# A change to a kernel

A Trainium2 kernel in raw Bass. Each change is traced through the code before it is run; then its result is given, and at the end why.

## The inputs

From the reference program:

~~~python
kernel_name = 'mk_prb_d4_jaxref_r8_2caa55'
~~~

The reference program's inputs, by name, type and shape:

~~~text
L0_attn_x: float32 [1, 2048, 128]
L0_attn_ln_g: float32 [128]
L0_attn_ln_b: float32 [128]
L0_attn_W_in: float32 [128, 512]
L0_attn_conv_w: float32 [256, 4]
L0_attn_conv_b: float32 [256]
L0_attn_W_x: float32 [256, 40]
L0_attn_W_dt: float32 [8, 256]
L0_attn_b_dt: float32 [256]
L0_attn_A_log: float32 [256, 16]
L0_attn_Dskip: float32 [256]
L0_attn_W_out: float32 [256, 128]
L0_ffn_w_gate: float32 [352, 128]
L0_ffn_w_up: float32 [352, 128]
L0_ffn_w_down: float32 [128, 352]
L1_attn_Wq: float32 [128, 128]
L1_attn_bq: float32 [128]
L1_attn_Wk: float32 [128, 128]
L1_attn_bk: float32 [128]
L1_attn_Wv: float32 [128, 128]
L1_attn_bv: float32 [128]
L1_attn_Wa: float32 [128, 1]
L1_attn_ba: float32 [1]
L1_attn_Wb: float32 [128, 1]
L1_attn_bb: float32 [1]
L1_attn_Wg: float32 [128, 128]
L1_attn_bg: float32 [128]
L1_attn_Wo: float32 [128, 128]
L1_attn_bo: float32 [128]
L1_ffn_router_w: float32 [8, 128]
L1_ffn_W1: float32 [8, 128, 512]
L1_ffn_b1: float32 [8, 512]
L1_ffn_W2: float32 [8, 512, 128]
L1_ffn_b2: float32 [8, 128]
L2_attn_Wq: float32 [128, 128]
L2_attn_bq: float32 [128]
L2_attn_Wk: float32 [128, 128]
L2_attn_bk: float32 [128]
L2_attn_Wv: float32 [128, 128]
L2_attn_bv: float32 [128]
L2_ffn_w_gate: int32 [384, 128]
L2_ffn_w_up: int32 [384, 128]
L2_ffn_w_down: int32 [128, 384]
L3_attn_Wq: float32 [128, 128]
L3_attn_bq: float32 [128]
L3_attn_Wk: float32 [128, 128]
L3_attn_bk: float32 [128]
L3_attn_Wv: float32 [128, 128]
L3_attn_bv: float32 [128]
L3_attn_Wo: float32 [128, 128]
L3_attn_bo: float32 [128]
L3_attn_m: float32 [16]
L3_ffn_w_gate: int32 [384, 128]
L3_ffn_w_up: int32 [384, 128]
L3_ffn_w_down: int32 [128, 384]
~~~

## The kernel

This version passes the check below. Parts that the changes do not touch are left out, as marked.

~~~python
import numpy as np
import concourse.bass as bass
from concourse import mybir
# ... lines 4 to 9 stand in the diff
ACT = mybir.ActivationFunctionType
AX = mybir.AxisListType
P = 128
T = 2048
TILES = T // P
BLK = 512
NBLK = T // BLK
TPB = BLK // P
LN_EPS = 1e-5
class Phase:
# ... lines 20 to 27 left out
    def sb(self, name, shape, dt=F32):
        return self.stack.enter_context(self.nc.sbuf_tensor(f"{self.name}_{name}", shape, dt))
    def sem(self, name):
        handle = self.nc.alloc_semaphore(f"{self.name}_{name}")
        Phase.semaphores.append(handle)
        return handle
# ... lines 34 to 39 left out
def blk(b):
    return bass.ts(b, BLK)
# ... lines 42 to 47 stand in the diff
        self.raw = ph.sb("raw", [P, len(layers), 3, HT, P], I32)
        self.wf = ph.sb("wf", [P, len(layers), 3, HT, P])
        self.loaded, self.cast, self.turned, self.copied = (ph.sem(n) for n in ("w_loaded", "w_cast", "w_turned", "w_copied"))
    def sync(self, sp):
        for n, layer in enumerate(self.layers):
            for i, w in enumerate(("w_gate", "w_up")):
                sp.dma_start(self.raw[:, n, i, :, :], self.W[f"L{layer}_ffn_{w}"].rearrange("(f p) d -> p f d", p=P)).then_inc(self.loaded, 16)
            sp.dma_start(self.raw[:, n, 2, :, :], self.W[f"L{layer}_ffn_w_down"].rearrange("p (f d) -> p f d", f=HT)).then_inc(self.loaded, 16)
    def scalar_cast(self, act):
        act.wait_ge(self.loaded, 48 * len(self.layers))
        self.nc.scalar.activation(self.wf[:, :, :, :, :], self.raw[:, :, :, :, :], ACT.Copy).then_inc(self.cast, 1)
    def tensor(self, pe, n):
        pe.wait_ge(self.cast, 1)
        if n >= len(self.banks):
            pe.wait_ge(self.copied, n - len(self.banks) + 1)
        for f in range(HT):
            last = self.nc.tensor.transpose(self.banks[n % len(self.banks)][:, bass.ts(f, P)], self.wf[:, n // 3, n % 3, f, :], self.S.ident[:, :])
        last.then_inc(self.turned, 1)
    def scalar(self, act, n):
# ... lines 67 to 73 stand in the diff
FT0 = 3
Q16 = 16
# ... lines 76 to 79 left out
def fp4_scale(nc, dve, src, tmp, steps, ready, n):
    amax, scale, inv, a, c = tmp
    wide = lambda v: v.unsqueeze(2).broadcast_to(list(src.shape))
    for i, make in enumerate((
            lambda: nc.vector.tensor_reduce(amax, src, AX.X, ALU.max, apply_absolute_value=True),
            lambda: nc.vector.tensor_scalar(scale, amax, 1.0 / 6.0, 1e-12, ALU.mult, ALU.max),
            lambda: nc.vector.reciprocal(inv, scale),
# ... lines 87 to 91 left out
def fp4_round(nc, pool, tmp, steps, ready, n):
    amax, scale, inv, a, c = tmp
    nc.gpsimd.tensor_tensor(a, a, c, ALU.add).then_inc(steps, 1)
    pool.wait_ge(steps, 2 * n + 1)
    nc.gpsimd.tensor_tensor(a, a, c, ALU.subtract).then_inc(steps, 1)
    pool.wait_ge(steps, 2 * n + 2)
    nc.gpsimd.tensor_tensor(a, a, scale.unsqueeze(2).broadcast_to(list(a.shape)), ALU.mult).then_inc(ready, 1)
def layer0_phases(nc, S, W):
    with Phase(nc, "l0") as big:
# ... lines 101 to 118 left out
        wdT = big.sb("wdT", [P, FT0, P])
# ... lines 120 to 126 left out
        zeroed, ln_loaded, cw_loaded, win_loaded, proj_loaded, ffn_loaded, rest_loaded = (
            big.sem(n) for n in ("zeroed", "ln_loaded", "cw_loaded", "win_loaded", "proj_loaded", "ffn_loaded", "rest_loaded"))
# ... lines 129 to 131 left out
        KIND = "DPDPTTPTTTPTTPTT" + (NBLK - 2) * "PTTPTTPTDTPTTPTT" + "PTTPTTPTDTPTTTTT"
# ... lines 133 to 136 left out
        with Phase(nc, "l0s") as ph:
            W2 = JT * BLK
# ... lines 139 to 142 left out
            b_all = ph.sb("b_all", [P, HRING * BLK + 16])
            c_wide = [v[:, 2 + at:2 + at + 2 * BLK].rearrange("p (s t) -> p s t", s=2)
                      for v in (c_rest, S.XF) for at in (0, 2 * BLK)]
            b_wide = [b_all[:, 2 + i * BLK:2 + (i + 1) * BLK] for i in range(HRING)]
# ... lines 147 to 156 left out
            xc = [ring[:, (RING + 2) * W2 + i * BLK:(RING + 2) * W2 + (i + 1) * BLK].rearrange("p (n q) -> p n q", q=Q16) for i in range(2)]
# ... lines 158 to 165 left out
            (stats_ready, moments_ready, sd_ready, norm_steps, v2_ready, sd2_ready, gains_ready, normed, normed2, turned, xm_ready,
             cw_wide, wins_ready) = (
                ph.sem(n) for n in ("stats_ready", "moments_ready", "sd_ready", "norm_steps", "v2_ready", "sd2_ready", "gains_ready", "normed",
                                    "normed2", "turned", "xm_ready", "cw_wide", "wins_ready"))
            (x_steps, x_scaled, x_round, xq_ready, w_steps, w_scaled, w_round, wq_ready, w_turned, w_copied) = (
                ph.sem(n) for n in ("x_steps", "x_scaled", "x_round", "xq_ready", "w_steps", "w_scaled", "w_round", "wq_ready", "w_turned", "w_copied"))
            (u_done, u_ready, z_done, z_ready, dbc_done, dbc_ready, dt_done, abs_ready, max_ready, ex_ready, q_ready, ln_ready, series, softened,
             dt_ready, dtu_ready, expd, negA_ready, diagD_ready) = (
                ph.sem(n) for n in ("u_done", "u_ready", "z_done", "z_ready", "dbc_done", "dbc_ready", "dt_done", "abs_ready", "max_ready",
                                    "ex_ready", "q_ready", "ln_ready", "series", "softened", "dt_ready", "dtu_ready", "expd", "negA_ready", "diagD_ready"))
            bc_stored = [ph.sem(f"bc_stored{b}") for b in range(NBLK)]
            decay = lambda n, j: S.bank[2 * (n % 2) + j]
            bank_b, bank_t, bank_y = S.bank[4], S.bank[5], S.bank[6:8]
            b_spread, bu_dve, bu_pool, decay_ready, h_ready, carried, hc_ready, y_added, gated = (
                ph.sem(n) for n in ("b_spread", "bu_dve", "bu_pool", "decay_ready", "h_ready", "carried", "hc_ready", "y_added", "gated"))
            last_ready, b_turned, b_kept, dtu_turned, dtu_kept, dtu_late, weighted, bu_turned = (
                ph.sem(n) for n in ("last_ready", "b_turned", "b_kept", "dtu_turned", "dtu_kept", "dtu_late", "weighted", "bu_turned"))
            b_loaded = [ph.sem(f"b_loaded{i}") for i in range(HRING)]
            c_loaded = [ph.sem(f"c_loaded{i}") for i in range(HRING)]
            block_of = lambda n: blk(n // DS)
            wide = lambda c: c.unsqueeze(1).broadcast_to([P, JT, BLK])
            with ph.block() as block:
                @block.sync
                def _(sp):
# ... lines 190 to 192 left out
                    def fetch(p):
# ... lines 194 to 198 left out
                        sp.dma_start(c_wide[at], bc_rows[s:s + 2, block_of(2 * p)].unsqueeze(0).broadcast_to([P, 2, BLK])).then_inc(c_loaded[at], 16)
                        for n in (2 * p, 2 * p + 1):
                            if KIND[n] == "P":
# ... lines 202 to 204 left out
                                sp.dma_start(b_wide[i % HRING], bc_rows[n % DS:n % DS + 1, block_of(n)].broadcast_to([P, BLK])).then_inc(b_loaded[i % HRING], 16)
# ... lines 206 to 383 left out
                def _(act):
# ... lines 385 to 396 left out
                    def mixer_in(b):
# ... lines 398 to 400 left out
                        nc.scalar.activation(XM[:, DC - 1 + b * BLK:DC - 1 + (b + 1) * BLK], S.bank[5][:, :], ACT.Identity,
                                             bias=b_col, scale=g_col).then_inc(xm_ready, 1)
                    def silu_u(b, j):
# ... lines 404 to 406 left out
                        nc.scalar.activation(UC[:, j, blk(b)], S.bank[j][:, :], ACT.Silu, bias=conv_b[j]).then_inc(u_ready, 1)
# ... lines 408 to 437 left out
                    def forget(n, j):
# ... lines 439 to 446 left out
                        dst = kept[number(n) % 2][:, j, :] if KIND[n] == "T" else decay(n, j)[:, :]
# ... lines 448 to 458 left out
                    def weight(n):
# ... lines 460 to 464 left out
                        for k in range(TPB):
                            last = nc.scalar.activation(buT[i % 2][:, k, :], dtuT[:, k, :], ACT.Identity,
                                                        scale=bT[:, n // DS * TPB + k, DR + n % DS:DR + n % DS + 1])
# ... lines 468 to 757 left out
        with Phase(nc, "l0f") as ph:
            UT = 2
            NU, UW, SETS = TILES // UT, UT * P, 3
            NQ = FF0 // Q16
            amax, scale, inv = ([ph.sb(f"{n}{i}", [P, UT, NQ]) for i in range(SETS)] for n in ("am", "sc", "in"))
            ha, hc_ = ([ph.sb(f"{n}{i}", [P, UT, NQ, Q16]) for i in range(SETS)] for n in ("ha", "hc"))
            xqT = DT[:, 0, :]
            sg = [ph.sb(f"sg{i}", [P, FF0]) for i in range(2 * UT)]
# ... lines 766 to 780 left out
            up_bank = lambda t: S.bank[2 + t % 4]
# ... lines 782 to 786 left out
            with ph.block() as block:
# ... lines 788 to 839 left out
                def _(pe):
# ... lines 841 to 857 left out
                    def turn(u):
# ... lines 859 to 862 left out
                        for f in range(FT0):
# ... lines 864 to 866 left out
                            dst = bank_co if f == 2 else bank_ab
# ... lines 868 to 939 left out
KVC = 2 * P + 2 + 8
NE, FFE = 8, 512
FE = FFE // P
# ... lines 943 to 952 left out
MIX_AT, TURN_AT, UNIT_AT = (5, 9, 13), (11, 15), (12, 14)
# ... lines 954 to 971 left out
def layer1_phases(nc, S, W):
    with Phase(nc, "l1") as big:
        KVA = big.sb("KVA", [P, CH, KVC])
        E = Experts(nc, S, big)
        col = lambda w: w.rearrange("(p a) -> p a", a=1)
        row = lambda w: w.rearrange("(a p) -> a p", a=1)
        with Phase(nc, "l1at") as att:
# ... lines 979 to 994 left out
            with Phase(nc, "l1m") as ph:
# ... lines 996 to 1002 left out
                hid = [piece(FE * BLK).rearrange("p (f c) -> p f c", f=FE) for i in range(2)]
# ... lines 1004 to 1019 left out
                wt, bwide = (prep[:, at:at + KVC] for at in (10 * BLK, 10 * BLK + KVC))
# ... lines 1021 to 1033 left out
                before = ph.sb("before", [P, P])
# ... lines 1035 to 1042 left out
                xcols = lambda b: S.XF[:, S.XPAD + b * BLK:S.XPAD + (b + 1) * BLK]
# ... lines 1044 to 1064 left out
                with ph.block() as block:
# ... lines 1066 to 1317 left out
                    def _(act):
# ... lines 1319 to 1329 left out
                        def decay(q):
# ... lines 1331 to 1333 left out
                            nc.scalar.activation(KT[q % 2], S.bank[0][:, :], ACT.Copy).then_inc(kt_ready, 1)
                            nc.scalar.activation(KBT[q % 2], S.bank[1][:, :], ACT.Copy).then_inc(kt_ready, 1)
# ... lines 1336 to 1342 left out
                            nc.scalar.activation(DEC[:, quads(q), :], DEC[:, quads(q), :], ACT.Exp, scale=-1.0).then_inc(dec_exp, 1)
# ... lines 1344 to 1347 left out
                        def copy_x(b):
                            act.wait_ge(x_turned, b + 1)
                            nc.scalar.activation(xcols(b), S.bank[4 + b % 2][:, :], ACT.Copy).then_inc(xf_ready, 1)
# ... lines 1351 to 1363 left out
                        for b in range(NBLK):
                            act.wait_ge(gate_done, b + 1)
# ... lines 1366 to 1371 left out
                        nc.scalar.activation(S.fade[:, :], S.msig[:, :], ACT.Exp, scale=-float(np.log(T))).then_inc(fade_ready, 1)
                        nc.scalar.activation(ab2[:, :, :], KVA[:, :, 2 * P:2 * P + 2], ACT.Abs).then_inc(ab_ready, 1)
                        act.wait_ge(ab_ready, 1)
                        nc.scalar.activation(ey2[:, :, :], ab2[:, :, :], ACT.Exp, scale=-1.0).then_inc(ey_ready, 1)
# ... lines 1376 to 1380 left out
                        nc.scalar.activation(probT[0:CH, :], bank_pt[0:CH, 0:P], ACT.Copy).then_inc(probT_ready, 1)
# ... lines 1382 to 1390 left out
                        for b in range(NBLK):
                            act.wait_ge(pr_done, b + 1)
                            nc.scalar.activation(prow[:, blk(b)], S.bank[b][:, :], ACT.Copy).then_inc(prow_ready, 1)
# ... lines 1394 to 1396 left out
                        nc.scalar.activation(rn[:, :], lss[:, :], ACT.Exp, scale=-0.5).then_inc(rn_ready, 1)
# ... lines 1398 to 1407 left out
                        nc.scalar.activation(gT[0:CH, :], bank_gt[0:CH, 0:P], ACT.Copy).then_inc(gT_ready, 1)
                        nc.scalar.activation(kdf[:, :], dif[:, :], ACT.Exp).then_inc(e_ready, 1)
                        scale_rows(1)
                        for j in range(CH):
# ... lines 1412 to 1417 left out
                            if 8 <= j < 12:
                                for t in range((j - 8) * TPB, (j - 7) * TPB):
                                    nc.scalar.activation(V[:, t, :], V[:, t, :], ACT.Copy, scale=beta[:, t:t + 1]).then_inc(v_ready, 1)
                        act.wait_ge(ranked, CH)
                        act.wait_ge(bg_ready, 1)
                        for t in range(CH):
                            last = nc.scalar.activation(KBG[:, t, :], K[:, t, :], ACT.Copy, scale=bg[:, t:t + 1])
                        last.then_inc(kbg_ready, 1)
                        for l in range(LEVELS):
                            for q in range(NBLK):
                                act.wait_ge(y_done, l * NBLK + q + 1)
                                nc.scalar.activation(flat(Y[:, q, :, :]), S.bank[2 * q][:, :], ACT.Copy).then_inc(y_ready, 1)
                        for q in range(NBLK):
                            act.wait_ge(w_done, q + 1)
                            nc.scalar.activation(flat(NWT[:, quads(q), :]), S.bank[2 * q + 1][:, :], ACT.Copy, scale=-1.0).then_inc(w_ready, 1)
                    @block.vector
                    def _(dve):
# ... lines 1435 to 1486 left out
                        for h in range(2):
# ... lines 1488 to 1500 left out
                            if h == 0:
# ... lines 1502 to 1504 left out
                                nc.vector.tensor_copy(bwide, S.bank[6][:, 0:KVC]).then_inc(bwide_ready, 1)
# ... lines 1506 to 1514 left out
                        for t in range(CH):
                            dve.wait_ge(kv_done, t + 1)
                            nc.vector.tensor_tensor(KVA[:, t, :], S.bank[t % 4][:, 0:KVC], bwide, ALU.add).then_inc(biased, 1)
                        dve.wait_ge(biased, CH)
                        step(nc.vector.tensor_reduce(mx[:, :], LG, AX.X, ALU.max))
                        nc.vector.tensor_tensor(sh, LG, eight(mx[:, :]), ALU.subtract).then_inc(sh_ready, 1)
# ... lines 1521 to 1540 left out
                        nc.vector.tensor_tensor(la2[:, :, :], mn2[:, :, :], ln2[:, :, :], ALU.subtract).then_inc(la_ready, 1)
# ... lines 1542 to 1544 left out
                        nc.vector.tensor_tensor(dif[:, :], bank_g[:, CH:2 * CH], g[:, :], ALU.subtract).then_inc(dif_ready, 1)
# ... lines 1546 to 1548 left out
                        for j in range(CH):
                            compare(j)
                            if j in (0, 11, 15):
                                zero.vector_out(dve, (0, 11, 15).index(j))
# ... lines 1553 to 1570 left out
                        for l in range(LEVELS):
                            for q in range(NBLK):
                                dve.wait_ge(z_done, l * NBLK + q + 1)
                                if l < LEVELS - 1:
                                    nc.vector.tensor_tensor(flat(TD[:, quads(q), :]), flat(TD[:, quads(q), :]), S.bank[2 * q + 1][:, :], ALU.subtract).then_inc(t_new, 1)
                                nc.vector.tensor_tensor(flat(TT[:, quads(q), :]), flat(TT[:, quads(q), :]), S.bank[2 * q][:, :],
                                                        ALU.subtract).then_inc(t_new, 1 if l < LEVELS - 1 else 2)
            clear_semaphores(nc, lasting)
            with Phase(nc, "l1s") as ph:
# ... lines 1580 to 1583 left out
                UT = [ph.sb(f"UT{i}", [P, P]) for i in range(2)]
# ... lines 1585 to 1598 left out
                hid = [work[:, i * HT * BLK:(i + 1) * HT * BLK].rearrange("p (f c) -> p f c", f=HT) for i in range(2)]
                wall = E.wall[:, :, :, :].rearrange("p e i f -> p (e i f)")
                at = 0
                def piece(n):
# ... lines 1603 to 1611 stand in the diff
                qk = [qk0, flat(KD[:, :, :])[:, 0:2 * BLK].rearrange("p (k d) -> p k d", k=TPB)]
                kvT, m2, heads, ss, nrm, rn3 = (KD[:, 8 + i, :] for i in range(6))
                qhT = QT
                qT = [piece(GW * QW) for i in range(2)]
                kT = [piece(GW * QW + 2 * REACH) for i in range(2)]
                v = [piece(GW * P).rearrange("p (j d) -> p j d", d=P) for i in range(2)]
# ... lines 1618 to 1623 stand in the diff
                (x_turned, xg_act, xg_dve, h_done, h_act, h_dve, y_done, ys_ready) = (
                    ph.sem(n) for n in ("x_turned", "xg_act", "xg_dve", "h_done", "h_act", "h_dve", "y_done", "ys_ready"))
                identb_made, qg_ready = (ph.sem(n) for n in ("identb_made", "qg_ready"))
                gathered = [ph.sem(f"gathered{b}") for b in range(NBLK)]
# ... lines 1628 to 1633 stand in the diff
                                        "ex_ready", "tot_ready", "rtot_ready", "pr_ready", "pr_turned", "pT_ready", "lo_done", "lo_ready"))
                gate_done, up_done, silu_done, hid_done, down_done, stored = (
                    ph.sem(n) for n in ("gate_done", "up_done", "silu_done", "hid_done", "down_done", "stored"))
                (late_loaded, heads_made, qkv_done, biased, squared, summed, rooted, clipped, rn_ready, unit, bo_added, q_turned, qhT_ready, kv_done,
                 kvT_ready, m2_done, m2_ready, o3_done, finished, written) = (
                    ph.sem(n) for n in ("late_loaded", "heads_made", "qkv_done", "biased", "squared", "summed", "rooted", "clipped", "rn_ready", "unit",
                                        "bo_added", "q_turned", "qhT_ready", "kv_done", "kvT_ready", "m2_done", "m2_ready", "o3_done", "finished", "written"))
                GX = -(-SLOTS // BLK)
                wide = lambda q: min(BLK, SLOTS - q * BLK)
# ... lines 1643 to 1646 left out
                NF = 2 * NBLK * HT
                gate_bank = [S.bank[i] for i in (6, 6, 2, 0, 2)] + [S.bank[0] for n in range(5, NF)]
                up_bank = [S.bank[i] for i in (7, 7, 3, 1, 7)] + [S.bank[1 + (n + 1) % 2] for n in range(5, NF)]
                out_bank, bank_t, bank_kv = S.bank[3], S.bank[4:6], S.bank[6]
                weights = lambda b: S.ffn[2 + b // NBLK]
                rows = lambda b: slice(b % NBLK * TPB, (b % NBLK + 1) * TPB)
                tokens = lambda b: range(b % NBLK * TPB, (b % NBLK + 1) * TPB)
                xcols = lambda b: S.XF[:, S.XPAD + b % NBLK * BLK:S.XPAD + (b % NBLK + 1) * BLK]
                with ph.block() as block:
                    @block.sync
                    def _(sp):
# ... lines 1658 to 1667 left out
                        for i, n in enumerate("qkv"):
                            sp.dma_start(wqkv3[:, i, :], W["L3_attn_W" + n]).then_inc(late_loaded, 16)
                            sp.dma_start(bwide[:, bass.ts(i, P)], row(W["L3_attn_b" + n]).broadcast_to([P, P])).then_inc(late_loaded, 16)
                        sp.dma_start(wo3[:, :], W["L3_attn_Wo"]).then_inc(late_loaded, 16)
                        sp.dma_start(bow[:, :], row(W["L3_attn_bo"]).broadcast_to([P, P])).then_inc(late_loaded, 16)
# ... lines 1673 to 1677 left out
                    def _(pool):
                        def fetch(b):
                            for t in range(b * TPB, (b + 1) * TPB):
                                nc.gpsimd.indirect_dma_start(out=S.XNT[:, t, :], out_offset=None, in_=S.gy,
                                                             in_offset=bass.IndirectOffsetOnAxis(ap=S.slot[:, t:t + 1], axis=0)).then_inc(gathered[b], 16)
# ... lines 1683 to 1688 stand in the diff
                            pool.wait_ge(root_steps, b + 1)
                            nc.gpsimd.tensor_tensor(rstd[:, rows(b)], var[:, rows(b)], power[:, :], ALU.pow).then_inc(rstd_ready, 1)
# ... lines 1691 to 1704 left out
                        root(1)
# ... lines 1706 to 1713 stand in the diff
                        def scale(b):
# ... lines 1715 to 1725 left out
                        for n, (base, cm, st) in enumerate(((0, 1, -HD), (HD - 1, -1, HD))):
                            pool.wait_ge(heads_made, n + 1)
# ... lines 1728 to 1742 stand in the diff
                    def _(pe):
# ... lines 1744 to 1814 left out
                        def mixed(b):
# ... lines 1816 to 1821 left out
                            elif b == 2:
                                pe.wait_ge(hid_done, 1)
                            else:
                                pe.wait_ge(silu_done, 2)
# ... lines 1826 to 1828 left out
                        def turn(b):
# ... lines 1830 to 1832 left out
                            elif b == 1:
                                pe.wait_ge(hid_done, 2)
                            else:
                                pe.wait_ge(xf_ready, b)
                            if b == NBLK:
                                pe.wait_ge(hid_done, HT + 2)
# ... lines 1839 to 1841 left out
                        def project(g):
                            q0, nw = GROUPS[g][0], len(GROUPS[g])
                            nq, k0 = nw * QW, S.XPAD + GROUPS[g][0] - REACH
                            pe.wait_ge(xf_ready, min(g + 1, NBLK))
                            if g == 0:
# ... lines 1847 to 1849 left out
                                pe.wait_ge(silu_done, HT)
# ... lines 1851 to 1861 left out
                        def scores(g):
                            nw = len(GROUPS[g])
                            bank = bank_s[g % 2]
                            if g == 0:
                                pe.wait_ge(identb_made, 1)
                                pe.wait_ge(hid_done, HT)
# ... lines 1868 to 1900 left out
                                last = nc.tensor.matmul(bank_o[:, bass.ts(j, QW)], v[g % 2][:, j, :], pT[:, bass.ts(j, QW)], start=True, stop=True)
                            last.then_inc(lo_done, 1)
# ... lines 1903 to 1909 stand in the diff
                                pe.wait_ge(silu_done, 1)
                            elif n == 2:
# ... lines 1912 to 1915 left out
                                pe.wait_ge(v_ready, NG)
                            elif n == 5:
# ... lines 1918 to 1924 stand in the diff
                                pe.wait_ge(ss_new, CH - 1)
                            elif n == 3:
                                pe.wait_ge(k_ready, NG)
                            elif n == 4:
# ... lines 1929 to 1935 stand in the diff
                                pe.wait_ge(lowered, NG)
                            else:
# ... lines 1938 to 1942 left out
                            for f in range(HT):
                                pe.wait_ge(hid_done, b * HT + f + 1)
                                for k in range(TPB):
                                    last = nc.tensor.matmul(out_bank[:, bass.ts(k, P)], hid[b % 2][:, f, bass.ts(k, P)], wdT[:, f, :],
                                                            start=(b >= NBLK and f == 0 and k == 0), stop=(f == HT - 1 and k == TPB - 1 and not mixed_rows))
# ... lines 1948 to 1951 left out
                        def heads_project(b):
                            pe.wait_ge(xf_ready, NBLK + b + 1)
# ... lines 1954 to 1959 left out
                            for k in range(TPB):
# ... lines 1961 to 1964 left out
                                nc.tensor.matmul(bank_t[k % 2][:, 0:3 * P], S.XF[:, c:c + P], flat(wqkv3[:, :, :]), start=True, stop=True).then_inc(qkv_done, 1)
# ... lines 1966 to 1985 left out
                        def units(b):
                            for f in range(HT):
                                gate_up(b * HT + f)
# ... lines 1989 to 1999 left out
                        for c in range(BEFORE, CH):
# ... lines 2001 to 2007 left out
                            if c in MIX_AT:
                                mixed(MIX_AT.index(c))
                            if c in TURN_AT:
                                turn(TURN_AT.index(c))
                            if c in UNIT_AT:
                                gate_up(UNIT_AT.index(c))
# ... lines 2014 to 2022 left out
                        for g in range(NG):
# ... lines 2024 to 2026 left out
                            else:
                                gate_up(HT + g + 2 - NG)
# ... lines 2029 to 2033 left out
                        gate_up(HT + 2)
# ... lines 2035 to 2047 left out
                        nc.tensor.matmul(bank_x[:, 0:P], kvT, wo3[:, :], start=True, stop=True).then_inc(m2_done, 1)
# ... lines 2049 to 2055 left out
                    def _(act):
                        def carry(c):
                            r = c % 2
                            act.wait_ge(u_done, c + 1)
                            nc.scalar.activation(U[r][:, :], S.bank[0][:, 0:P], ACT.Copy).then_inc(u_ready, 1)
# ... lines 2061 to 2063 left out
                            nc.scalar.activation(UT[r][:, :], S.bank[1][:, 0:P], ACT.Copy).then_inc(ut_ready, 1)
                        def experts():
                            for q in range(0, GX, 2):
                                act.wait_ge(x_turned, q + 1)
                                nc.scalar.activation(XG[:, q * BLK:q * BLK + wide(q)], S.bank[q][:, 0:wide(q)], ACT.Copy).then_inc(xg_act, 1)
# ... lines 2069 to 2073 left out
                                    nc.scalar.activation(hidx[e % 2][:, f, :], S.bank[f][:, 0:CAP], ACT.Relu,
                                                         bias=E.b1[:, e * FE + f:e * FE + f + 1]).then_inc(h_act, 1)
# ... lines 2076 to 2086 stand in the diff
                            act.wait_ge(q_done, g + 1)
                            if g >= 2:
# ... lines 2089 to 2092 left out
                        def values(g):
# ... lines 2094 to 2097 left out
                            nc.scalar.activation(v[g % 2][:, 0:nw, :], bank_v[:, 0:nw * P].rearrange("p (j d) -> p j d", d=P), ACT.Copy).then_inc(v_ready, 1)
                        def exponents(g):
                            nw = len(GROUPS[g])
                            act.wait_ge(lowered, g + 1)
                            nc.scalar.activation(ex[g % 2][:, 0:nw, :], ex[g % 2][:, 0:nw, :], ACT.Exp, scale=SCALE).then_inc(ex_ready, 1)
                        def copy_rows(g):
# ... lines 2104 to 2107 left out
                            nc.scalar.activation(pT[:, 0:nq], bank_p[:, 0:nq], ACT.Copy).then_inc(pT_ready, 1)
# ... lines 2109 to 2118 left out
                        for c in range(BEFORE, CH):
                            carry(c)
                            if c in TURN_AT:
                                copy_x(TURN_AT.index(c))
                            if c in UNIT_AT:
                                silu(UNIT_AT.index(c))
                        silu(2)
                        act.wait_ge(loaded, 16 * 7)
                        queries_keys(0)
                        values(0)
                        exponents(0)
                        queries_keys(1)
                        values(1)
                        copy_x(2)
                        for g in range(NG):
                            copy_rows(g)
                            if g + 1 < NG:
                                exponents(g + 1)
# ... lines 2137 to 2143 left out
                        def heads_queries(b):
                            act.wait_ge(q_turned, b + 1)
                            nc.scalar.activation(qhT[:, blk(b)], bank_t[0][:, :], ACT.Copy).then_inc(qhT_ready, 1)
# ... lines 2147 to 2153 left out
                            nc.scalar.activation(nrm, ss, ACT.Sqrt).then_inc(rooted, 1)
                        def silus(b):
                            for f in range(HT):
                                silu(b * HT + f)
                        silus(1)
                        silus(2)
                        for b in range(NBLK):
                            copy_x(NBLK + b)
                            heads_squares(b)
                            silus(b + 3)
                            heads_root(b)
                            if b:
                                heads_queries(b - 1)
# ... lines 2167 to 2169 left out
                        nc.scalar.activation(m2, bank_x[:, 0:P], ACT.Copy).then_inc(m2_ready, 1)
                    @block.vector
                    def _(dve):
# ... lines 2173 to 2188 left out
                        def experts():
                            for q in range(1, GX, 2):
                                dve.wait_ge(x_turned, q + 1)
                                nc.vector.tensor_copy(XG[:, q * BLK:q * BLK + wide(q)], S.bank[q][:, 0:wide(q)]).then_inc(xg_dve, 1)
# ... lines 2193 to 2225 left out
                        def normalise(b):
                            dve.wait_ge(rstd_ready, b + 1)
                            for t in tokens(b):
                                last = nc.vector.tensor_scalar(S.XNT[:, t, :], S.X[:, t, :], mv[:, t, 0:1], rstd[:, t:t + 1], ALU.subtract, ALU.mult)
                            last.then_inc(normed, 1)
                        def hidden(n):
                            b, f = divmod(n, HT)
                            dve.wait_ge(up_done, n + 1)
# ... lines 2234 to 2240 stand in the diff
                            s = bank_s[g % 2][0:QW, 0:nw * P].rearrange("p (j d) -> p j d", d=P)
                            nc.vector.tensor_reduce(mx[:, g % 2, 0:nw], s, AX.X, ALU.max).then_inc(mx_ready, 1)
# ... lines 2243 to 2245 left out
                            nc.vector.tensor_tensor(ex[g % 2][:, 0:nw, :], s, mx[:, g % 2, 0:nw].unsqueeze(2).broadcast_to([QW, nw, P]),
                                                    ALU.subtract).then_inc(lowered, 1)
# ... lines 2248 to 2264 left out
                        def heads_bias(b, ks):
                            if b >= 2:
                                dve.wait_ge(kv_done, b - 1)
                            for k in ks:
                                dve.wait_ge(qkv_done, b * TPB + k + 1)
                                nc.vector.tensor_tensor(qkv[b % 2][:, k, :], bank_t[k % 2][:, 0:3 * P], bwide[:, :], ALU.add).then_inc(biased, 1)
# ... lines 2271 to 2291 left out
                        for c in range(BEFORE, CH):
# ... lines 2293 to 2298 left out
                            if c in HID_AT:
                                hidden(HID_AT.index(c))
                            if c in SUM_AT:
                                moments(SUM_AT.index(c))
                            if c in NORM_AT:
                                normalise(NORM_AT.index(c))
# ... lines 2305 to 2317 left out
                        for n in range(HT, 2 * HT):
# ... lines 2319 to 2321 left out
                        hidden(2 * HT)
                        hidden(2 * HT + 1)
                        normalise(NBLK)
                        hidden(2 * HT + 2)
                        for b in range(NBLK):
                            n = (b + 3) * HT
# ... lines 2328 to 2345 left out
                        for n in range((2 * NBLK - 1) * HT, 2 * NBLK * HT):
# ... lines 2347 to 2354 left out
class Experts:
    def __init__(self, nc, S, big):
        self.w0 = big.sb("w0", [P, 2, FFE])
# ... lines 2358 to 2363 left out
        self.zero_loaded, self.rows_loaded, self.masked, self.added, self.b2_ready = (
            big.sem(n) for n in ("zero_loaded", "rows_loaded", "masked", "added", "b2_ready"))
        self.w_loaded = [big.sem(f"w_loaded{e}") for e in range(NE)]
        self.scattered = big.sem("scattered")
        self.stored = big.sem("stored")
        self.stores = 2 * 16 * (NE - 1)
    def both(self, e):
        return self.wall[:, e - 1, :, :] if e else self.w0[:, :, :]
# ... lines 2372 to 2395 left out
class ExpertZero:
    def __init__(self, nc, S, E, ph, hid, up_bank, out_bank):
        self.nc, self.S, self.E, self.hid, self.up_bank, self.out_bank = nc, S, E, hid, up_bank, out_bank
        self.h_done, self.h_ready, self.y_done, self.y_ready = (ph.sem(n) for n in ("zh_done", "zh_ready", "zy_done", "zy_ready"))
    def tensor_up(self, pe, j):
        b, f = divmod(j, FE)
        at = self.S.XPAD + b * BLK
        if j >= 2:
            pe.wait_ge(self.h_ready, j - 1)
        self.nc.tensor.matmul(self.up_bank[j % 2][:, :], self.E.up(0)[:, bass.ts(f, P)], self.S.XF[:, at:at + BLK],
                              start=True, stop=True).then_inc(self.h_done, 1)
    def tensor_out(self, pe, t):
# ... lines 2408 to 2412 left out
        for f in range(FE):
            last = self.nc.tensor.matmul(out, self.hid[b % 2][:, f, bass.ts(k, P)], self.E.down(0)[:, f, :], start=(f == 0), stop=(f == FE - 1))
        last.then_inc(self.y_done, 1)
    def scalar_up(self, act, j):
# ... lines 2417 to 2420 left out
        self.nc.scalar.activation(self.hid[b % 2][:, f, :], self.up_bank[j % 2][:, :], ACT.Relu, bias=self.E.b1[:, f:f + 1]).then_inc(self.h_ready, 1)
# ... lines 2422 to 2430 left out
def program(nc, W, out):
    S = Shared()
    Phase.semaphores = []
    with Phase(nc, "all") as ph:
        S.bank = [ph.stack.enter_context(nc.psum_tensor(f"bank{i}", [P, 512], F32)) for i in range(8)]
        S.XPAD = 2
        S.chained = CHAINED
        S.X = ph.sb("X", [P, TILES, P])
        S.XNT = ph.sb("XNT", [P, TILES, P])
        S.TMPT = ph.sb("TMPT", [P, TILES, P])
        S.XF = ph.sb("XF", [P, T + 2 * S.XPAD])
        S.OUTF = ph.sb("OUTF", [P, T])
        S.ident = ph.sb("ident", [P, P])
# ... lines 2444 to 2450 stand in the diff
        S.out = out.rearrange("a (n p) d -> p (a n) d", p=P)
        S.gy = nc.dram_tensor("gy", (SLOTS + T, P), F32, kind="Internal").ap()
        S.x_loaded = [ph.sem(f"x_loaded{b}") for b in range(NBLK)]
        const = ph.sem("const")
# ... lines 2455 to 2488 left out
~~~

## The check

Each version is built for the chip and then run in the instruction-level simulator with its race detector on. The run must end, and the outputs must be finite and agree with the reference within bounds. A version can fail by a data race, a semaphore race, a deadlock, NaN or inf, wrong values, a read of memory that it has not written, or a refusal by the build. The simulator fills memory that was never written with NaN and refuses most reads of bytes that still belong to an earlier tile.

## Change 1, to the kernel above

~~~diff
--- before.py
+++ after.py
@@ -4,6 +4,7 @@
 from contextlib import ExitStack
 F32 = mybir.dt.float32
 BF16 = mybir.dt.bfloat16
+F32R = mybir.dt.float32r
 I32 = mybir.dt.int32
 U32 = mybir.dt.uint32
 ALU = mybir.AluOpType
@@ -42,6 +43,7 @@
 HID = 384
 HT = HID // P
 FFN_LAYERS = (2, 3)
+QSCALE = 1.0 / 127.0
 class FfnWeights:
     def __init__(self, nc, S, W, layers, ph, banks):
         self.nc, self.S, self.W, self.layers, self.banks = nc, S, W, layers, banks
@@ -67,7 +69,7 @@
         act.wait_ge(self.turned, n + 1)
         wguT, wdT = self.S.ffn[self.layers[n // 3]]
         dst = wguT[:, n % 3, :] if n % 3 < 2 else wdT[:, :, :].rearrange("p f d -> p (f d)")
-        self.nc.scalar.activation(dst, self.banks[n % len(self.banks)][:, 0:HID], ACT.Copy, scale=1.0 / 127.0).then_inc(self.copied, 1)
+        self.nc.scalar.activation(dst, self.banks[n % len(self.banks)][:, 0:HID], ACT.Copy, scale=1.0 if n % 3 < 2 else QSCALE).then_inc(self.copied, 1)
 DI, DS, DC, DR = 256, 16, 4, 8
 JT = DI // P
 FF0 = 352
@@ -1603,9 +1605,9 @@
                     nonlocal at
                     at += n
                     return wall[:, at - n:at]
-                wqkv3 = ph.sb("wqkv3", [P, 3, P])
-                bwide = ph.sb("bwide", [P, 3 * P])
-                wo3, bow = (ph.sb(n, [P, P]) for n in ("wo3", "bow"))
+                w0 = E.w0[:, :, :].rearrange("p i f -> p (i f)")
+                wqkv3, bwide = w0[:, 0:3 * P].rearrange("p (i d) -> p i d", d=P), w0[:, 3 * P:6 * P]
+                wo3, bow = w0[:, 6 * P:7 * P], w0[:, 7 * P:8 * P]
                 flat = lambda a: a.rearrange("p k d -> p (k d)")
                 qkv = [flat(a[:, :, :])[:, 0:TPB * 3 * P].rearrange("p (k d) -> p k d", k=TPB) for a in (TT, NWT)]
                 sq, qk0 = (flat(DEC[:, :, :])[:, i * 2 * BLK:(i + 1) * 2 * BLK].rearrange("p (k d) -> p k d", k=TPB) for i in range(2))
@@ -1618,6 +1620,7 @@
                 ex, pr = ([piece(GW * P)[0:QW, :].rearrange("p (j d) -> p j d", d=P) for i in range(2)] for n in range(2))
                 pT = piece(GW * QW)
                 sg = [piece(BLK) for i in range(2)]
+                xhi, xlo = ([ph.sb(f"{n}{i}", [P, BLK], F32R) for i in range(2)] for n in ("xhi", "xlo"))
                 (loaded, zeroed, u_done, ut_done, u_ready, ut_ready, s_done, st_new, ss_new, p_done, p_ready, o_done, og_ready, yo_done) = (
                     ph.sem(n) for n in ("loaded", "zeroed", "u_done", "ut_done", "u_ready", "ut_ready", "s_done", "st_new", "ss_new", "p_done",
                                         "p_ready", "o_done", "og_ready", "yo_done"))
@@ -1628,6 +1631,7 @@
                 (row_added, x_ready, stats_ready, moments_ready, power_made, root_steps, rstd_ready, normed, row_turned, xf_ready) = (
                     ph.sem(n) for n in ("row_added", "x_ready", "stats_ready", "moments_ready", "power_made", "root_steps", "rstd_ready",
                                         "normed", "row_turned", "xf_ready"))
+                xhi_ready, xlo_ready = (ph.sem(n) for n in ("xhi_ready", "xlo_ready"))
                 (q_done, k_done, v_done, q_ready, k_ready, v_ready, scored, mx_ready, lowered, ex_ready, tot_ready, rtot_ready, pr_ready,
                  pr_turned, pT_ready, lo_done, lo_ready) = (
                     ph.sem(n) for n in ("q_done", "k_done", "v_done", "q_ready", "k_ready", "v_ready", "scored", "mx_ready", "lowered",
@@ -1683,6 +1687,11 @@
                         def add_rows(b):
                             pool.wait_ge(gathered[b], 16 * TPB)
                             nc.gpsimd.tensor_tensor(S.X[:, rows(b), :], S.X[:, rows(b), :], S.XNT[:, rows(b), :], ALU.add).then_inc(row_added, 1)
+                        def lower_part(b):
+                            pool.wait_ge(xhi_ready, b + 1)
+                            if b >= 2:
+                                pool.wait_ge(up_done, (b - 1) * HT)
+                            nc.gpsimd.tensor_tensor(xlo[b % 2][:, :], xcols(b), xhi[b % 2][:, :].bitcast(F32), ALU.subtract).then_inc(xlo_ready, 1)
                         def root(b):
                             pool.wait_ge(moments_ready, b + 1)
                             nc.gpsimd.tensor_scalar(var[:, rows(b)], mv[:, rows(b), 1], LN_EPS, None, ALU.add).then_inc(root_steps, 1)
@@ -1706,8 +1715,12 @@
                         fetch(3)
                         add_rows(2)
                         add_rows(3)
+                        lower_part(0)
                         root(2)
+                        lower_part(1)
                         root(3)
+                        lower_part(2)
+                        lower_part(3)
                         def add_bias(b):
                             pool.wait_ge(normed, NBLK + b + 1)
                             nc.gpsimd.tensor_tensor(S.X[:, rows(b), :], S.X[:, rows(b), :], bow[:, :].unsqueeze(1).broadcast_to([P, TPB, P]), ALU.add).then_inc(bo_added, 1)
@@ -1728,15 +1741,19 @@
                             nc.gpsimd.affine_select(out=heads.rearrange("p (h e) -> p h e", e=HD), in_=heads.rearrange("p (h e) -> p h e", e=HD),
                                                     compare_op=ALU.is_ge, fill=0.0, base=base,
                                                     pattern=[[st, HEADS], [0, HD]], channel_multiplier=cm).then_inc(heads_made, 1)
+                        lower_part(NBLK)
                         root(NBLK + 1)
                         add_bias(0)
                         scale(0)
+                        lower_part(NBLK + 1)
                         root(NBLK + 2)
                         add_bias(1)
                         scale(1)
+                        lower_part(NBLK + 2)
                         root(NBLK + 3)
                         add_bias(2)
                         scale(2)
+                        lower_part(NBLK + 3)
                         add_bias(3)
                         scale(3)
                     @block.tensor
@@ -1903,7 +1920,8 @@
                         def gate_up(n):
                             b, f = divmod(n, HT)
                             wguT = weights(b)[0]
-                            pe.wait_ge(xf_ready, b + 1)
+                            pe.wait_ge(xhi_ready, b + 1)
+                            pe.wait_ge(xlo_ready, b + 1)
                             if n == 0:
                                 pe.wait_ge(x_ready, 2)
                             elif n == 1:
@@ -1918,7 +1936,8 @@
                                 pe.wait_ge(silu_done, 4)
                             else:
                                 pe.wait_ge(silu_done, n)
-                            nc.tensor.matmul(gate_bank[n][:, :], wguT[:, 0, bass.ts(f, P)], xcols(b), start=True, stop=True).then_inc(gate_done, 1)
+                            nc.tensor.matmul(gate_bank[n][:, :], wguT[:, 0, bass.ts(f, P)], xhi[b % 2][:, :], start=True, stop=False)
+                            nc.tensor.matmul(gate_bank[n][:, :], wguT[:, 0, bass.ts(f, P)], xlo[b % 2][:, :], start=False, stop=True).then_inc(gate_done, 1)
                             if n == 1:
                                 pe.wait_ge(x_ready, 3)
                             elif n == 2:
@@ -1929,7 +1948,8 @@
                                 pe.wait_ge(xf_ready, NBLK)
                             elif n >= 5:
                                 pe.wait_ge(hid_done, n - 1)
-                            nc.tensor.matmul(up_bank[n][:, :], wguT[:, 1, bass.ts(f, P)], xcols(b), start=True, stop=True).then_inc(up_done, 1)
+                            nc.tensor.matmul(up_bank[n][:, :], wguT[:, 1, bass.ts(f, P)], xhi[b % 2][:, :], start=True, stop=False)
+                            nc.tensor.matmul(up_bank[n][:, :], wguT[:, 1, bass.ts(f, P)], xlo[b % 2][:, :], start=False, stop=True).then_inc(up_done, 1)
                         def down(b, mixed_rows=False):
                             wdT = weights(b)[1]
                             if b == 0:
@@ -2076,11 +2096,15 @@
                         def copy_x(b):
                             act.wait_ge(row_turned, b + 1)
                             nc.scalar.activation(xcols(b), bank_x[:, :], ACT.Copy).then_inc(xf_ready, 1)
+                            act.wait_ge(xf_ready, b + 1)
+                            if b >= 2:
+                                act.wait_ge(up_done, (b - 1) * HT)
+                            nc.scalar.activation(xhi[b % 2][:, :], xcols(b), ACT.Copy).then_inc(xhi_ready, 1)
                         def silu(n):
                             act.wait_ge(gate_done, n + 1)
                             if n >= 2:
                                 act.wait_ge(hid_done, n - 1)
-                            nc.scalar.activation(sg[n % 2], gate_bank[n][:, :], ACT.Silu).then_inc(silu_done, 1)
+                            nc.scalar.activation(sg[n % 2], gate_bank[n][:, :], ACT.Silu, scale=QSCALE).then_inc(silu_done, 1)
                         def queries_keys(g):
                             nq = len(GROUPS[g]) * QW
                             nk = nq + 2 * REACH
@@ -2234,7 +2258,7 @@
                             dve.wait_ge(silu_done, n + 1)
                             if f == 0 and b >= 2:
                                 dve.wait_ge(down_done, b - 1)
-                            nc.vector.tensor_tensor(hid[b % 2][:, f, :], up_bank[n][:, :], sg[n % 2], ALU.mult).then_inc(hid_done, 1)
+                            nc.vector.scalar_tensor_tensor(hid[b % 2][:, f, :], up_bank[n][:, :], QSCALE, sg[n % 2], ALU.mult, ALU.mult).then_inc(hid_done, 1)
                         def largest(g):
                             nw = len(GROUPS[g])
                             dve.wait_ge(scored, g + 1)
@@ -2444,7 +2468,7 @@
         S.ones = ph.sb("ones", [P, P])
         S.eps = ph.sb("eps", [P, 1])
         S.one_col = S.ones
-        S.ffn = {layer: (ph.sb(f"wguT{layer}", [P, 2, HID]), ph.sb(f"wdT{layer}", [P, HT, P])) for layer in FFN_LAYERS}
+        S.ffn = {layer: (ph.sb(f"wguT{layer}", [P, 2, HID], F32R), ph.sb(f"wdT{layer}", [P, HT, P])) for layer in FFN_LAYERS}
         S.slot = ph.sb("slot", [P, TILES], U32)
         S.mask = ph.sb("mask", [P, 3, P], BF16)
         S.mwide, S.msig, S.fade = (ph.sb(n, [P, 1]) for n in ("mwide", "msig", "fade"))
~~~

### Trace

1. The diff in order.
 - Header: new name `F32R`; new constant `QSCALE = 1/127`.
 - `FfnWeights.scalar`: the gate and up copies get scale 1.0, the down copy keeps 1/127.
 - l1s storage: `wqkv3`, `bwide`, `wo3`, `bow` become views of `E.w0`. New `xhi0/1`, `xlo0/1`, each [128, 512] F32R. New semaphores `xhi_ready`, `xlo_ready`.
 - Pool: `lower_part(b)` for b = 0..7 writes `xlo[b % 2]`.
 - PE `gate_up`: waits on `xhi_ready` and `xlo_ready`; each matmul becomes a pair (hi with start, lo with stop).
 - ACT `copy_x(b)`: a second activation writes `xhi[b % 2]`, after a wait on `xf_ready` and, for b >= 2, on `up_done >= (b - 1) * HT`. `silu` gets `scale=QSCALE`.
 - DVE `hidden`: `scalar_tensor_tensor` with `QSCALE`.
 - `S.ffn` gate/up weights become F32R.

2. Scaling. `wguT` now holds raw integer weights, so gate and up are each 127 times larger. Silu takes `scale=QSCALE`, and the Trainium skill's page on ScalarE says the function is applied to scale * in + bias, so silu sees the right argument. `hidden` computes (up * QSCALE) * sg. `wdT` keeps 1/127 through `n % 3 == 2`. The arithmetic agrees.

3. Views of `E.w0`. Its shape is [P, 2, 512], 1024 columns. The pieces are 0:384, 384:768, 768:896 and 896:1024, exactly 8 * 128. `w0` serves expert 0 (`both(0)`), which `ExpertZero` reads in the earlier phase l1m. The l1s experts that read it, if any, stand in left-out lines. The loads into these views are issued by sync in l1s. No overlap between the four views.

4. Space. Added: 4 * 2048 = 8192 bytes per partition. Removed: 1536 + 1536 + 512 + 512 = 4096. Net growth is 4096 bytes; the total cannot be formed from the printed lines.

5. Operands. `xhi` is written by ACT as F32R, `xlo` by Pool as F32R, `wguT` by ACT as F32R. Pool reads `xcols(b)` and `xhi`, all SBUF, so the rule that GpSimd cannot touch PSUM is kept. The DVE instruction has one PSUM input (`up_bank`) and one SBUF input. The PE pair has both operands F32R. The Trainium skill does not say whether a builder objects to any of these outputs, so a small doubt remains.

6. Accumulation pair. Does anything else open a group in the same bank between hi and lo? The two matmuls are adjacent in PE program order, the first with start=True. Only the second increments `gate_done` or `up_done`, and matmuls complete in order, so one increment per n stays right.

7. Buffer reuse. `xhi[b % 2]` for b = 2 replaces block 0. Readers of block 0 are `gate_up(0..2)`, ending in `up_done` = 3 = (2-1)*3. For b = 3 the readers are `gate_up(3..5)`, `up_done` = 6. Memory-wise this is right. The Pool write of `xlo` has the same wait and also waits for `xhi_ready >= b + 1`. `xhi` is read by Pool at b-2 as well; PE's `xlo_ready` wait precedes its up matmul, so that read is covered too.

8. Is the wait in `copy_x` reachable on ACT's in-order stream? For b = 0 and 1 there is no new wait on PE. In the chunk loop ACT runs `copy_x(0)` at c = 11, `silu(0)` at 12, `silu(1)` at 14, `copy_x(1)` at 15, then `silu(2)`. For `copy_x(2)`, `up_done >= 3` needs `gate_up(2)`. Its up wait is `ss_new, CH - 1`, and `silu(2)` earlier on ACT already needs its gate half. Its other operands come from block 0. No loop through ACT appears there.

9. `copy_x(3)`. Its call is in left-out lines, so its position has to be derived. ACT's later tail is printed: `silus(1)`, `silus(2)`, then `for b in range(NBLK): copy_x(NBLK + b)`. `silus(1)` is exactly `silu(3)`, `silu(4)`, `silu(5)`.
 `silu(5)` waits `gate_done >= 6`, from `gate_up(5)` on PE. That follows `gate_up(4)`: the group loop calls `gate_up(HT + g + 2 - NG)`, giving 3 and 4 in its last trips, then `gate_up(HT + 2)` is 5. The up half of n = 4 waits `pe.wait_ge(xf_ready, NBLK)`, i.e. 4, and that fourth increment comes from `copy_x(3)`. So `copy_x(3)` must be issued before `silu(5)`; and since nothing but silus sits inside `silus(1)`, it is issued before `silus(1)`. Otherwise the passing kernel would itself stop.

10. What `copy_x(3)` now needs. After the first activation `xf_ready` becomes 4, then `act.wait_ge(up_done, (3 - 1) * 3)` = 6 stands in ACT's stream. `up_done` = 6 requires both halves of `gate_up(5)`. The gate half of n = 5 waits `pe.wait_ge(silu_done, 4)`, under `elif n == 5:`. Its up half waits `hid_done >= 4`.

11. Can `silu_done` reach 4 earlier? `silu(0)`, `silu(1)`, `silu(2)` give 3. The fourth is `silu(3)`, first instruction of `silus(1)`, behind `copy_x(3)` on the same sequencer. Might left-out lines hold another silu? `silus(1)` already performs 3, 4 and 5 once each, and `silus(2)` 6 to 8, so an extra one would break the one-per-n counting. `hid_done >= 4` depends on `silu(3)` as well, through `dve.wait_ge(silu_done, n + 1)`.

12. The cycle: ACT holds in `copy_x(3)` on `up_done >= 6` (value at most 5); PE holds in `gate_up(5)` on `silu_done >= 4` (value 3); `silu(3)` is behind the ACT wait. Before the change `copy_x(3)` held no wait on `up_done`, so ACT went on to `silu(3)`. No timing avoids this.

13. Pool afterwards. `lower_part(3)` waits `xhi_ready >= 4`, which never arrives, so `heads_made` and later steps are also held. This follows from the same stop. In `lower_part(0)` and `(1)` the waits are on `copy_x(0)` and `copy_x(1)`, reached normally.

14. Weighing. The wait cycle is certain on every schedule, once the build accepts the kernel. Values and buffer ordering look sound. The remaining alternative is a build refusal over the F32R operands or the 4096 extra bytes, which no printed line shows. The forecast is a hang around `copy_x(3)`, `gate_up(5)` and `silu(3)`.

Verdict before the run: it deadlocks (chance of passing: 4 in 100).

### Result

The version deadlocked.

~~~text
DeadlockException: Deadlock detected!
simulate(): machine quiescent with 24 timeline(s) still parked — deadlock:
  Core 0: ACT waits for PE, PE waits for ACT.
  Core 0: ACT is stuck at I-7032 (Activation, kernel.py:2102): l1s_up_done (Sem173) is 3 and must be >= 6. PE I-6412 (Matmult, kernel.py:1952) would add 1, but comes 41 instructions after I-6355, where PE is stuck; 20 more instructions would add to it.
  Core 0: PE is stuck at I-6355 (Matmult, kernel.py:1877): l1s_v_ready (Sem160) is 2 and must be >= 3. ACT I-7035 (Activation, kernel.py:2122) would add 1, but comes 2 instructions after I-7032, where ACT is stuck; 2 more instructions would add to it.
  Core 0: PL is stuck at I-5642 (EventSemaphore, just befo
~~~

## Trying a fix

Steps 10 to 12 found it: line 2102 is the `xhi` cast of `copy_x(3)`, parked with `l1s_up_done` 3 of 6. PE parks earlier than step 12 says, on `l1s_v_ready` 2 of 3, which ACT's `values` would raise later. The cast must follow `silu(5)`; the `xf_ready` copy must stay.

~~~diff
--- before.py
+++ after.py
@@ -2097,4 +2097,7 @@
                             act.wait_ge(row_turned, b + 1)
                             nc.scalar.activation(xcols(b), bank_x[:, :], ACT.Copy).then_inc(xf_ready, 1)
+                            if b != NBLK - 1:
+                                upper_part(b)
+                        def upper_part(b):
                             act.wait_ge(xf_ready, b + 1)
                             if b >= 2:
@@ -2181,4 +2184,5 @@
                                 silu(b * HT + f)
                         silus(1)
+                        upper_part(NBLK - 1)
                         silus(2)
                         for b in range(NBLK):
~~~

`copy_x(3)` still raises `xf_ready`, and ACT goes on. After `silu(5)`, `gate_done` is 6 and `hid_done` at least 4, so `up_done` reaches 6 without ACT. `gate_up(9)` is the first to need the fourth cast. `xhi_ready` keeps its order and SBUF use is unchanged. Pool's `lower_part(3)` now runs later and delays the head masks. Left-out Pool waits, or F32R values never yet compared, are the main risks. Chance of passing: 72 in 100.

The patched version passed the check.

The run confirms that moving the fourth cast ends the deadlock, with values within bounds; the patched version was not run on a chip. The patch cures the fault. It gives up casting block 3 directly after its copy. "The cast must follow `silu(5)`" is false: `gate_up(5)` waits for `silu_done` 4 and `hid_done` 4, so it must follow `silu(3)`. Nor is `gate_up(9)` first to need that cast: `lower_part(3)` waits on it too.

## Why change 1 failed

The rule comes from the code and message: a wait blocks everything later on its engine's in-order stream. In the kernel before the change `copy_x` held no wait on `up_done`, so ACT went on to the values and silus that PE needed. The Trainium skill gives each engine its own instruction stream and calls ScalarE's queue strict FIFO, so a chip would hang too (not run).

The trace in hindsight. Steps 9 and 10 decided it: they place `copy_x(3)` before `silus(1)` and give its new wait the value 6. Step 12 is false in "PE holds in `gate_up(5)` on `silu_done >= 4`": PE stopped earlier, on `v_ready`. Step 14 repeats this with "a hang around `copy_x(3)`, `gate_up(5)` and `silu(3)`". The cycle in steps 10 to 12 does exist in the code, but the `v_ready` cycle is met first; the patched version removes both. Step 9 rested on a derived position, since the call is left out; the message fits it. The runs settle the doubts of steps 4 and 5: the F32R operands and the 4096 added bytes built.

To carry over. When a reuse wait is added inside a helper that an in-order engine calls early, find for each call which instruction gives the awaited count, and check whether that instruction, or any instruction ahead of it on its own engine, needs work queued later on the waiting engine.
